# A change to a kernel

A Trainium2 kernel in Tile for eight cores. Each change is traced through the code before it is run; then its result is given, and at the end why.

## The inputs

From the reference program:

~~~python
kernel_name = 'mk_sandwich_d1_jaxref_r4_6e304d'
~~~

The reference program's inputs, by name, type and shape, before any split over the cores:

~~~text
L0_attn_x: bfloat16 [8, 1024, 256]
L0_attn_norm_w: bfloat16 [256]
L0_attn_in_proj_w: bfloat16 [256, 1024]
L0_attn_conv_w: bfloat16 [512, 1, 4]
L0_attn_conv_b: bfloat16 [512]
L0_attn_A_log: bfloat16 [512, 16]
L0_attn_D: bfloat16 [512]
L0_attn_x_proj_w: bfloat16 [512, 33]
L0_attn_dt_proj_w: bfloat16 [1, 512]
L0_attn_dt_proj_b: bfloat16 [512]
L0_attn_out_proj_w: bfloat16 [512, 256]
L0_ffn_gate_weight: bfloat16 [16, 256]
L0_ffn_e_bias: bfloat16 [16]
L0_ffn_gate_proj: bfloat16 [16, 128, 256]
L0_ffn_up_proj: bfloat16 [16, 128, 256]
L0_ffn_down_proj: bfloat16 [16, 256, 128]
~~~

## The kernel

This version passes the check below.

~~~python
import concourse.bass as bass
import concourse.tile as tile
from concourse import mybir
from contextlib import ExitStack
bf = mybir.dt.bfloat16
f16 = mybir.dt.float16
f32 = mybir.dt.float32
u32 = mybir.dt.uint32
ALU = mybir.AluOpType
AF = mybir.ActivationFunctionType
ET = mybir.EngineType
NS = 16
CH = (128, 256, 256, 256, 128)
NCH = len(CH)
OFF = [sum(CH[:i]) for i in range(NCH)]
LOOK, LAG = 8, 4
DVE_C = ()
def wait(k):
    for _ in range(k):
        yield
def input_shard_spec():
    return {"L0_attn_x": (("core_a", "core_b", "hbm"), None, None)}
def kernel(tc, ins, outs):
    nc = tc.nc
    V, A, G, P = nc.vector, nc.scalar, nc.gpsimd, nc.tensor
    out = outs[0]
    x_in = ins["L0_attn_x"]
    with ExitStack() as es:
        cst = es.enter_context(tc.sbuf_pool(name="cst", bufs=1))
        ck = es.enter_context(tc.sbuf_pool(name="ck", bufs=2))
        c1 = es.enter_context(tc.sbuf_pool(name="c1", bufs=1))
        da = es.enter_context(tc.sbuf_pool(name="da", bufs=10))
        rot = es.enter_context(tc.sbuf_pool(name="rot", bufs=3))
        sm = es.enter_context(tc.sbuf_pool(name="sm", bufs=2))
        s1 = es.enter_context(tc.sbuf_pool(name="s1", bufs=1))
        dr = es.enter_context(tc.tile_pool(name="dr", bufs=2, space=bass.MemoryType.DRAM))
        p_ub = es.enter_context(tc.psum_pool(name="p_ub", bufs=3))
        p_y = es.enter_context(tc.psum_pool(name="p_y", bufs=1))
        p_mm = es.enter_context(tc.psum_pool(name="p_mm", bufs=2))
        p_acc = es.enter_context(tc.psum_pool(name="p_acc", bufs=2))
        es.enter_context(tc.manual_schedule(engines={ET.Activation, ET.PE, ET.DVE, ET.Pool}))
        x_sb = cst.tile([128, 8, 256], bf, name="x_sb")
        xv = x_in[0].rearrange("(b p) d -> p b d", p=128)
        w_raw = cst.tile([128, 2, 1024], bf, name="w_raw")
        wv = ins["L0_attn_in_proj_w"].rearrange("(k p) n -> p k n", p=128)
        nw = cst.tile([128, 2], bf, name="nw")
        cw = cst.tile([128, 4, 4], bf, name="cw")
        cbr = cst.tile([1, 512], bf, name="cbr")
        xp_r = cst.tile([128, 4, 33], bf, name="xp_r")
        dtwb = cst.tile([2, 512], bf, name="dtwb")
        al_r = cst.tile([128, 4, NS], bf, name="al_r")
        D_r = cst.tile([128, 4], bf, name="D_r")
        wo = cst.tile([128, 4, 256], bf, name="wo")
        eb = cst.tile([128, 16], bf, name="eb")
        nc.sync.dma_start(out=x_sb[:, 0:1], in_=xv[:, 0:1])
        nc.sync.dma_start(out=w_raw[:, :, 0:512], in_=wv[:, :, 0:512])
        with nc.allow_non_contiguous_dma(reason="small weights"):
            nc.gpsimd.dma_start(out=nw[:], in_=ins["L0_attn_norm_w"].rearrange("(k p) -> p k", p=128))
            nc.sync.dma_start(out=cw[:], in_=ins["L0_attn_conv_w"].rearrange("(b p) o k -> p b (o k)", p=128))
            nc.sync.dma_start(out=al_r[:], in_=ins["L0_attn_A_log"].rearrange("(b p) s -> p b s", p=128))
            nc.sync.dma_start(out=cbr[:], in_=ins["L0_attn_conv_b"].rearrange("(o n) -> o n", o=1))
            nc.sync.dma_start(out=xp_r[:], in_=ins["L0_attn_x_proj_w"].rearrange("(b p) n -> p b n", p=128))
            nc.sync.dma_start(out=dtwb[0:1, :], in_=ins["L0_attn_dt_proj_w"][:, :])
            nc.sync.dma_start(out=dtwb[1:2, :], in_=ins["L0_attn_dt_proj_b"].rearrange("(o n) -> o n", o=1))
            nc.sync.dma_start(out=w_raw[:, :, 512:1024], in_=wv[:, :, 512:1024])
            nc.sync.dma_start(out=D_r[:], in_=ins["L0_attn_D"].rearrange("(b p) -> p b", p=128))
        nc.sync.dma_start(out=x_sb[:, 1:8], in_=xv[:, 1:8])
        nc.sync.dma_start(out=wo[:], in_=ins["L0_attn_out_proj_w"].rearrange("(b p) n -> p b n", p=128))
        nc.sync.dma_start(out=eb[:], in_=ins["L0_ffn_e_bias"].rearrange("(o e) -> o e", o=1).to_broadcast([128, 16]))
        gwT = cst.tile([128, 2, 16], bf, name="gwT")
        gT = cst.tile([128, 2, 2048], bf, name="gT")
        uTw = cst.tile([128, 2, 2048], bf, name="uTw")
        dT = cst.tile([128, 1, 4096], bf, name="dT")
        def load_transposed():
            nc.sync.dma_start_transpose(out=gwT[:], in_=ins["L0_ffn_gate_weight"][:, :])
            nc.sync.dma_start_transpose(out=gT[:], in_=ins["L0_ffn_gate_proj"].rearrange("e i h -> (e i) h"))
            nc.sync.dma_start_transpose(out=uTw[:], in_=ins["L0_ffn_up_proj"].rearrange("e i h -> (e i) h"))
            nc.sync.dma_start_transpose(out=dT[:], in_=ins["L0_ffn_down_proj"].rearrange("e h i -> (e h) i"))
        ones = cst.tile([128, 128], f32, name="ones")
        V.memset(ones[:], 1.0)
        ones16 = cst.tile([1, 256], f16, name="ones16")
        V.memset(ones16[:], 1.0)
        mhalf = cst.tile([128, 4, 2], f32, name="mhalf")
        V.memset(mhalf[:], -0.5)
        def ident(name, dt):
            t = cst.tile([128, 128], dt, name=name)
            G.affine_select(t[:], ones[:], pattern=[[-1, 128]], compare_op=ALU.is_equal, fill=0.0, base=0, channel_multiplier=1)
            return t
        i16 = ident("i16", f16)
        ibf = ident("ibf", bf)
        i32 = ident("i32", f32)
        iota_i = cst.tile([128, 4, 16], u32, name="iota_i")
        G.iota(iota_i[:], pattern=[[0, 4], [1, 16]], base=0, channel_multiplier=0)
        iota_f = cst.tile([128, 4, 16], f32, name="iota_f")
        G.tensor_copy(iota_f[:], iota_i[:])
        Aneg = cst.tile([128, 4, NS], f32, name="Aneg")
        A.activation(Aneg[:], al_r[:], AF.Exp)
        xl = cst.tile([128, 8, 256], f16, name="xl")
        def ln1(b0, nj):
            stt = sm.tile([128, 2, 6], f32, name="stt")
            mv = sm.tile([128, 2, 2], f32, name="mv")
            rs = sm.tile([128, 2, 2], f32, name="rs")
            xn = sm.tile([128, 2, 256], f16, name="xn")
            for j in range(nj):
                V.bn_stats(stt[:, j], x_sb[:, b0 + j])
                yield
            for j in range(nj):
                V.bn_aggr(mv[:, j], stt[:, j])
            yield
            V.tensor_scalar(rs[:, 0:nj, 0], mv[:, 0:nj, 1], 1e-5, None, op0=ALU.add)
            V.tensor_scalar(rs[:, 0:nj, 1], mv[:, 0:nj, 1], 1.0 + 1e-6, 1e-11, op0=ALU.mult, op1=ALU.add)
            yield
            G.tensor_tensor(rs[:, 0:nj], rs[:, 0:nj], mhalf[:, 0:nj], op=ALU.pow)
            yield from wait(3)
            for j in range(nj):
                V.tensor_scalar(xn[:, j], x_sb[:, b0 + j], mv[:, j, 0:1], rs[:, j, 1:2], op0=ALU.subtract, op1=ALU.mult)
            yield
            for j in range(nj):
                V.tensor_scalar(xl[:, b0 + j], x_sb[:, b0 + j], mv[:, j, 0:1], rs[:, j, 0:1], op0=ALU.subtract, op1=ALU.mult)
            return xn
        def run(g):
            try:
                while True:
                    next(g)
            except StopIteration as e:
                return e.value
        xn0 = run(ln1(0, 1))
        w_in = cst.tile([128, 2, 1024], f16, name="w_in")
        for k in range(2):
            V.tensor_scalar(w_in[:, k, 0:512], w_raw[:, k, 0:512], nw[:, k:k + 1], None, op0=ALU.mult)
        cdiag = cst.tile([128, 4, 4, 128], f16, name="cdiag")
        for b in range(4):
            for k in range(4):
                V.tensor_scalar(cdiag[:, b, k], i16[:], cw[:, b, k:k + 1], None, op0=ALU.mult)
        for k in range(2):
            V.tensor_scalar(w_in[:, k, 512:1024], w_raw[:, k, 512:1024], nw[:, k:k + 1], None, op0=ALU.mult)
        xp = cst.tile([128, 4, 64], f16, name="xp")
        G.memset(xp[:], 0.0)
        G.tensor_copy(xp[:, :, 0:1], xp_r[:, :, 0:1])
        G.tensor_copy(xp[:, :, 32:64], xp_r[:, :, 1:33])
        V.tensor_scalar(Aneg[:], Aneg[:], -1.0, None, op0=ALU.mult)
        ddiag = cst.tile([128, 4, 128], f16, name="ddiag")
        for b in range(4):
            V.tensor_scalar(ddiag[:, b], i16[:], D_r[:, b:b + 1], None, op0=ALU.mult)
        st = cst.tile([128, 4, NS], f32, name="st")
        hist = cst.tile([128, 4, 3], f16, name="hist")
        V.memset(hist[:], 0.0)
        ctx = [dict() for _ in range(NCH)]
        hold = [False]
        def pre(c):
            d = ctx[c]
            T = CH[c]
            nj, nb, o = T // 128, 512 // T, OFF[c] // 128
            nh = 4 // nb
            xn = xn0
            if c > 0:
                xn = yield from ln1(o, nj)
                yield from wait(3)
            xnT = c1.tile([128, 2, 256], f16, name="xnT")
            pT = p_mm.tile([128, 2, 256], f16, name="pT", tag="mm")
            for j in range(nj):
                for k in range(2):
                    P.transpose(pT[:, k, 128 * j:128 * j + 128], xn[:, j, 128 * k:128 * k + 128], i16[:])
            A.copy(xnT[:, :, 0:T], pT[:, :, 0:T])
            yield from wait(2)
            xb = c1.tile([128, 4, 259], f16, name="xb")
            G.tensor_copy(xb[:, :, 0:3], hist[:])
            for h in range(nh):
                ps = p_mm.tile([128, nb, T], f32, name="ps_in", tag="mm")
                for i in range(nb):
                    b = nb * h + i
                    for k in range(2):
                        P.matmul(ps[:, i], lhsT=w_in[:, k, 128 * b:128 * b + 128], rhs=xnT[:, k, 0:T], start=(k == 0), stop=(k == 1))
                (V.tensor_copy if c == 0 else A.copy)(xb[:, nb * h:nb * h + nb, 3:3 + T], ps[:])
                yield
            yield
            if c + 1 < NCH:
                G.tensor_copy(hist[:], xb[:, :, T:T + 3])
            xc = ck.tile([128, 4, T], f16, name="xc")
            zs = ck.tile([128, 4, T], f16, name="zs")
            def conv(h):
                ps = p_mm.tile([128, nb, T], f32, name="ps_cv", tag="mm")
                for i in range(nb):
                    b = nb * h + i
                    for k in range(4):
                        P.matmul(ps[:, i], lhsT=cdiag[:, b, k], rhs=xb[:, b, k:k + T], start=(k == 0), stop=False)
                    P.matmul(ps[:, i], lhsT=cbr[:, 128 * b:128 * b + 128], rhs=ones16[:, 0:T], start=False, stop=True)
                return ps
            def zmm(h):
                ps = p_mm.tile([128, nb, T], f32, name="ps_z", tag="mm")
                for i in range(nb):
                    b = nb * h + i
                    for k in range(2):
                        P.matmul(ps[:, i], lhsT=w_in[:, k, 512 + 128 * b:640 + 128 * b], rhs=xnT[:, k, 0:T], start=(k == 0), stop=(k == 1))
                return ps
            cv = []
            for h in range(nh):
                cv.append(conv(h))
                yield
            hold[0] = True
            for h in range(nh):
                A.activation(xc[:, nb * h:nb * h + nb], cv[h][:], AF.Silu)
            for h in range(nh):
                ps = zmm(h)
                A.activation(zs[:, nb * h:nb * h + nb], ps[:], AF.Silu)
            hold[0] = False
            yield from wait(2)
            xd_p = p_mm.tile([64, T], f32, name="xd_p", tag="mm")
            for b in range(4):
                P.matmul(xd_p[:], lhsT=xp[:, b], rhs=xc[:, b], start=(b == 0), stop=(b == 3))
            xd = ck.tile([64, T], f16, name="xd")
            A.activation(xd[:], xd_p[:], AF.Identity, bias=i32[0:64, 1:2])
            c_dr = dr.tile([16, T], f16, name="c_dr")
            nc.sync.dma_start(out=c_dr[:], in_=xd[48:64, :])
            Cb = ck.tile([128, NS, T], f16, name="Cb")
            for q in range(2):
                nc.sync.dma_start(out=Cb[:, 8 * q:8 * q + 8], in_=c_dr[8 * q:8 * q + 8].unsqueeze(0).to_broadcast([128, 8, T]))
            xdT_p = p_mm.tile([128, nj, 16], f32, name="xdT_p", tag="mm")
            for j in range(nj):
                for b in range(4):
                    P.matmul(xdT_p[:, j], lhsT=xc[:, b, 128 * j:128 * j + 128], rhs=xp[:, b, 32:48], start=(b == 0), stop=(b == 3))
            yield
            BT = ck.tile([128, nj, NS], f16, name="BT")
            V.tensor_copy(BT[:], xdT_p[:])
            yield
            dt = ck.tile([128, 4, T], f32, name="dt")
            u = c1.tile([128, 4, T], f16, name="u")
            bd = ck.tile([128, nj, NS, 128], f16, name="bd")
            def mkbd(q):
                for j in range(nj):
                    G.affine_select(
                        bd[:, j, 8 * q:8 * q + 8], BT[:, j, 8 * q:8 * q + 8].unsqueeze(2).to_broadcast([128, 8, 128]),
                        pattern=[[0, 8], [-1, 128]], compare_op=ALU.is_equal, fill=0.0, base=0, channel_multiplier=1,
                    )
                    if c > 0:
                        yield
            dps = []
            for h in range(nh):
                ps = p_mm.tile([128, nb, T], f32, name="ps_dt", tag="mm")
                for i in range(nb):
                    b = nb * h + i
                    P.matmul(ps[:, i], lhsT=dtwb[:, 128 * b:128 * b + 128], rhs=xd[0:2, :], start=True, stop=True)
                dps.append(ps)
            for h in range(nh):
                A.activation(dt[:, nb * h:nb * h + nb], dps[h][:], AF.Softplus)
            d["dt"] = dt
            yield from mkbd(0)
            for h in range(nh):
                (V if c == 0 else G).tensor_tensor(u[:, nb * h:nb * h + nb], dt[:, nb * h:nb * h + nb], xc[:, nb * h:nb * h + nb], op=ALU.mult)
                yield
            yield from mkbd(1)
            yield from wait(3)
            uT = ck.tile([128, nj, 512], f16, name="uT")
            for j in range(nj):
                pu = p_mm.tile([128, 512], f16, name="pu", tag="mm")
                for b in range(4):
                    P.transpose(pu[:, 128 * b:128 * b + 128], u[:, b, 128 * j:128 * j + 128], i16[:])
                if c == 0:
                    V.tensor_copy(uT[:, j], pu[:])
                else:
                    A.copy(uT[:, j], pu[:])
                yield
            d.update(bd=bd, Cb=Cb, xc=xc, zs=zs, uT=uT)
        ticks = []
        for c in range(NCH):
            sp = 512 // CH[c]
            for b in range(4):
                for s0 in range(0, NS, sp):
                    ticks.append((c, b, s0, sp))
        NT = len(ticks)
        ubs, das, hts, hcs = {}, {}, {}, {}
        yp2 = p_y.tile([128, 2, 256], f32, name="yp2")
        def emit_ub(n):
            c, b, s0, sp = ticks[n]
            d = ctx[c]
            T = CH[c]
            ub = p_ub.tile([128, sp, T], f32, name="ub")
            for j in range(T // 128):
                P.matmul(ub[:, :, 128 * j:128 * j + 128], lhsT=d["uT"][:, j, 128 * b:128 * b + 128], rhs=d["bd"][:, j, s0:s0 + sp], start=True, stop=True)
            ubs[n] = ub
        def emit_exp(n):
            c, b, s0, sp = ticks[n]
            T = CH[c]
            das[n] = da.tile([128, sp, T], f16, name="dA")
            for i in range(sp):
                A.activation(das[n][:, i], ctx[c]["dt"][:, b], AF.Exp, scale=Aneg[:, b, s0 + i:s0 + i + 1])
        def emit_scan(n, half):
            c, b, s0, sp = ticks[n]
            T = CH[c]
            gi = s0 // sp % 2
            if gi == 0 and half == 0:
                hts[0] = rot.tile([128, 2 * sp, T], bf, name="h", tag="h", bufs=4)
            h = hts[0]
            for i in range(sp // 2 * half, sp // 2 * (half + 1)):
                s = s0 + i
                init = 0.0 if c == 0 else st[:, b, s:s + 1]
                V.tensor_tensor_scan(h[:, gi * sp + i], das[n][:, i], ubs[n][:, i], init, op0=ALU.mult, op1=ALU.add)
            if half == 0:
                return
            ubs.pop(n)
            das.pop(n)
            if gi == 1:
                g0 = s0 - sp
                hc = rot.tile([128, 2 * sp, T], bf, name="hc", tag="hc")
                eng = V if (b, g0 // 4) in DVE_C else G
                eng.tensor_tensor(hc[:], h[:], ctx[c]["Cb"][:, g0:g0 + 2 * sp], op=ALU.mult)
                hcs[n] = hc
                if c + 1 < NCH:
                    V.tensor_copy(st[:, b, g0:g0 + 2 * sp], h[:, :, T - 1])
        def emit_y(n):
            if n not in hcs:
                return
            c, b, s0, sp = ticks[n]
            d = ctx[c]
            T = CH[c]
            if s0 == sp:
                P.matmul(yp2[:, b % 2, 0:T], lhsT=ddiag[:, b], rhs=d["xc"][:, b], start=True, stop=False)
            hc = hcs.pop(n)
            last = s0 + sp == NS
            for i in range(2 * sp):
                P.matmul(yp2[:, b % 2, 0:T], lhsT=ibf[:], rhs=hc[:, i], start=False, stop=(last and i == 2 * sp - 1))
            return (c, b) if last else None
        def emit_yz(cb):
            if cb is None:
                return
            c, b = cb
            d = ctx[c]
            if b == 0:
                d["yz"] = ck.tile([128, 4, CH[c]], bf, name="yz")
            V.tensor_tensor(d["yz"][:, b], yp2[:, b % 2, 0:CH[c]], d["zs"][:, b], op=ALU.mult)
            if b == 3:
                d["y_done"] = True
        def stats(dst, src):
            stt = sm.tile([128, 6], f32, name="stt2")
            V.bn_stats(stt[:], src)
            V.bn_aggr(dst, stt[:])
        def rstd(mv, nj):
            r = sm.tile([128, 2], f32, name="rstd")
            V.tensor_scalar(r[:, 0:nj], mv[:, 0:nj, 1], 1e-5, None, op0=ALU.add)
            yield
            G.tensor_tensor(r[:, 0:nj], r[:, 0:nj], mhalf[:, 0, 0:nj], op=ALU.pow)
            yield from wait(3)
            return r
        def unit_a(c):
            d = ctx[c]
            T = CH[c]
            nj, o = T // 128, OFF[c] // 128
            while "y_done" not in d:
                yield
            yield
            yz = d["yz"]
            mv = sm.tile([128, 2, 2], f32, name="mv_o")
            x1 = sm.tile([128, nj, 256], f32, name="x1")
            xf = s1.tile([128, nj, 256], f32, name="xf")
            po = p_acc.tile([128, nj, 256], f32, name="po", tag="acc")
            for j in range(nj):
                P.matmul(po[:, j], lhsT=i16[:], rhs=xl[:, o + j], start=True, stop=False)
                for b in range(4):
                    P.matmul(po[:, j], lhsT=yz[:, b, 128 * j:128 * j + 128], rhs=wo[:, b], start=False, stop=(b == 3))
            yield from wait(2)
            for j in range(nj):
                stats(mv[:, j], po[:, j])
                yield
            r = yield from rstd(mv, nj)
            mv2 = sm.tile([128, 2, 2], f32, name="mv_o2")
            for j in range(nj):
                V.scalar_tensor_tensor(x1[:, j], po[:, j], r[:, j:j + 1], x_sb[:, o + j], op0=ALU.mult, op1=ALU.add)
                yield
            for j in range(nj):
                stats(mv2[:, j], x1[:, j])
                yield
            r2 = yield from rstd(mv2, nj)
            m1 = sm.tile([128, 2], f32, name="m1")
            G.tensor_tensor(m1[:, 0:nj], mv[:, 0:nj, 0], r[:, 0:nj], op=ALU.mult)
            m2 = sm.tile([128, 2], f32, name="m2")
            for j in range(nj):
                V.scalar_tensor_tensor(m2[:, j:j + 1], mv2[:, j, 0:1], -1.0, r2[:, j:j + 1], op0=ALU.mult, op1=ALU.mult)
            yield from wait(2)
            hl = s1.tile([128, 2, nj, 256], bf, name="hl")
            for j in range(nj):
                A.activation(xf[:, j], x1[:, j], AF.Identity, scale=r2[:, j:j + 1], bias=m2[:, j:j + 1])
            A.copy(hl[:, 0], xf[:])
            yield from wait(2)
            (V if c == NCH - 1 else G).tensor_tensor(hl[:, 1], xf[:], hl[:, 0], op=ALU.subtract)
            yield from wait(4)
            xfT = sm.tile([128, 2, 2, T], bf, name="xfT")
            pT = p_mm.tile([128, 2, 2, T], bf, name="pTf", tag="mm")
            for q in range(2):
                for j in range(nj):
                    for k in range(2):
                        P.transpose(pT[:, q, k, 128 * j:128 * j + 128], hl[:, q, j, 128 * k:128 * k + 128], ibf[:])
            A.copy(xfT[:], pT[:])
            d.update(x1=x1, xfT=xfT, m1=m1)
            yield from wait(2)
        def unit_b(c):
            d = ctx[c]
            T = CH[c]
            nj = T // 128
            while "xfT" not in d:
                yield
            xfT = d["xfT"]
            yield from wait(1)
            pl = p_mm.tile([128, nj, 16], f32, name="pl", tag="mm")
            for j in range(nj):
                n = 0
                for q in range(2):
                    for k in range(2):
                        P.matmul(pl[:, j], lhsT=xfT[:, q, k, 128 * j:128 * j + 128], rhs=gwT[:, k], start=(n == 0), stop=(n == 3))
                        n += 1
            while hold[0]:
                yield
            sc = sm.tile([128, nj, 16], f32, name="sc")
            A.activation(sc[:], pl[:], AF.Exp, scale=-1.0)
            yield from wait(4)
            V.tensor_scalar(sc[:], sc[:], 1.0, None, op0=ALU.add)
            yield
            V.reciprocal(sc[:], sc[:])
            yield
            sf = sm.tile([128, nj, 16], f32, name="sf")
            V.tensor_tensor(sf[:], sc[:], eb[:].unsqueeze(1).to_broadcast([128, nj, 16]), op=ALU.add)
            yield
            sv = sf[:].rearrange("p j (g a c) -> p (j g) a c", a=2, c=2)
            mx = sm.tile([128, 4 * nj, 2], f32, name="mx")
            su = sm.tile([128, 4 * nj, 2], f32, name="su")
            V.tensor_tensor(mx[:], sv[:, :, :, 0], sv[:, :, :, 1], op=ALU.max)
            V.tensor_tensor(su[:], sv[:, :, :, 0], sv[:, :, :, 1], op=ALU.add)
            gs = sm.tile([128, nj, 8], f32, name="gs")
            V.memset(gs[:], -1e30)
            yield
            gv = gs[:, :, 0:4]
            mxj = mx[:].rearrange("p (j g) a -> p j g a", j=nj)
            suj = su[:].rearrange("p (j g) a -> p j g a", j=nj)
            V.tensor_tensor(gv, mxj[:, :, :, 0], mxj[:, :, :, 1], op=ALU.add)
            yield
            V.tensor_tensor(gv, gv, suj[:, :, :, 0], op=ALU.max)
            yield
            V.tensor_tensor(gv, gv, suj[:, :, :, 1], op=ALU.max)
            yield
            g8 = sm.tile([128, nj, 8], f32, name="g8")
            gi = sm.tile([128, nj, 8], u32, name="gi")
            gif = sm.tile([128, nj, 2], f32, name="gif")
            for j in range(nj):
                V.max(g8[:, j], gs[:, j])
            yield
            for j in range(nj):
                V.max_index(gi[:, j], g8[:, j], gs[:, j])
            yield
            V.tensor_copy(gif[:], gi[:, :, 0:2])
            yield
            gm = sm.tile([128, nj, 2, 4], f32, name="gm")
            for j in range(nj):
                V.tensor_tensor(gm[:, j], iota_f[:, 0:2, 0:4], gif[:, j].unsqueeze(2).to_broadcast([128, 2, 4]), op=ALU.is_equal)
            yield
            gmm = sm.tile([128, nj, 4], f32, name="gmm")
            V.tensor_tensor(gmm[:], gm[:, :, 0], gm[:, :, 1], op=ALU.add)
            yield
            tm = sm.tile([128, nj, 16], f32, name="tm")
            V.tensor_tensor(
                tm[:].rearrange("p j (g a) -> p j g a", g=4), sf[:].rearrange("p j (g a) -> p j g a", g=4),
                gmm[:].unsqueeze(3).to_broadcast([128, nj, 4, 4]), op=ALU.mult)
            yield
            t8 = sm.tile([128, nj, 8], f32, name="t8")
            ti = sm.tile([128, nj, 8], u32, name="ti")
            tif = sm.tile([128, nj, 4], f32, name="tif")
            for j in range(nj):
                V.max(t8[:, j], tm[:, j])
            yield
            for j in range(nj):
                V.max_index(ti[:, j], t8[:, j], tm[:, j])
            yield
            V.tensor_copy(tif[:], ti[:, :, 0:4])
            yield
            oh = sm.tile([128, nj, 4, 16], f32, name="oh")
            for j in range(nj):
                V.tensor_tensor(oh[:, j], iota_f[:], tif[:, j].unsqueeze(2).to_broadcast([128, 4, 16]), op=ALU.is_equal)
            yield
            o2 = sm.tile([128, nj, 2, 16], f32, name="o2")
            V.tensor_tensor(o2[:], oh[:, :, 0:2], oh[:, :, 2:4], op=ALU.add)
            yield
            ws = sm.tile([128, nj, 16], f32, name="ws")
            V.tensor_tensor(ws[:], o2[:, :, 0], o2[:, :, 1], op=ALU.add)
            yield
            V.tensor_tensor(ws[:], ws[:], sc[:], op=ALU.mult)
            yield
            den = sm.tile([128, nj], f32, name="den")
            V.reduce_sum(den[:], ws[:], axis=mybir.AxisListType.X)
            yield
            V.tensor_scalar(den[:], den[:], 1e-20, None, op0=ALU.add)
            yield
            V.reciprocal(den[:], den[:])
            yield
            V.tensor_tensor(ws[:], ws[:], den[:].unsqueeze(2).to_broadcast([128, nj, 16]), op=ALU.mult)
            yield from wait(3)
            pc = p_mm.tile([16, T], f32, name="pc", tag="mm")
            for j in range(nj):
                P.transpose(pc[:, 128 * j:128 * j + 128], ws[:, j], i32[:])
            yield from wait(2)
            cT = sm.tile([16, T], bf, name="cT")
            V.tensor_copy(cT[:], pc[:])
            cd = dr.tile([16, T], bf, name="cd")
            nc.sync.dma_start(out=cd[:], in_=cT[:])
            while c > 0 and "m_done" not in ctx[c - 1]:
                yield
            cB = s1.tile([128, 16, T], bf, name="cB")
            nc.sync.dma_start(out=cB[:], in_=cd[:].unsqueeze(0).to_broadcast([128, 16, T]))
            d["cB"] = cB
        def unit_m(c):
            d = ctx[c]
            T = CH[c]
            nj, ep = T // 128, 512 // T
            nt = 16 // ep
            last_c = c == NCH - 1
            while "xfT" not in d:
                yield
            xfT = d["xfT"]
            yield
            s = rot.tile([128, 16, T], bf, name="s_act", tag="s_act", bufs=2)
            def half(w, e0):
                p = p_mm.tile([128, ep, T], f32, name="pgu", tag="mm")
                for i in range(ep):
                    for k in range(2):
                        P.matmul(p[:, i], lhsT=w[:, k, 128 * (e0 + i):128 * (e0 + i) + 128], rhs=xfT[:, 0, k], start=(k == 0), stop=(k == 1))
                return p
            while hold[0]:
                yield
            hold[0] = True
            pg = half(gT, 0)
            yield
            for t in range(nt):
                A.activation(s[:, ep * t:ep * t + ep], pg[:], AF.Silu)
                if t + 1 < nt:
                    pg = half(gT, ep * (t + 1))
                    yield
            hold[0] = False
            n_a = n_a2 = n_dn = 0
            acc = None
            age = []
            pu = None
            step = 0
            while n_dn < nt:
                if n_a < nt:
                    if pu is not None:
                        sl = s[:, ep * n_a:ep * n_a + ep]
                        V.tensor_tensor(sl, sl, pu[:], op=ALU.mult)
                        n_a += 1
                        pu = None
                    if n_a < nt:
                        pu = half(uTw, ep * n_a)
                if n_a2 < n_a and "cB" in d and (last_c or step % 2 == 0):
                    sl = s[:, ep * n_a2:ep * n_a2 + ep]
                    (V if last_c else G).tensor_tensor(sl, sl, d["cB"][:, ep * n_a2:ep * n_a2 + ep], op=ALU.mult)
                    n_a2 += 1
                    age.append(step)
                if age and (step - age[0] >= (1 if last_c else 6)):
                    age.pop(0)
                    if acc is None:
                        acc = p_acc.tile([128, nj, 256], f32, name="acc", tag="acc")
                    for e in range(ep * n_dn, ep * n_dn + ep):
                        for j in range(nj):
                            P.matmul(acc[:, j], lhsT=s[:, e, 128 * j:128 * j + 128], rhs=dT[:, 0, 256 * e:256 * e + 256], start=(e == 0 and j == 0), stop=(e == 15), skip_group_check=True)
                    n_dn += 1
                step += 1
                yield
            d["m_done"] = True
            yield from wait(2)
            x1 = d["x1"]
            o = OFF[c]
            mv3 = sm.tile([128, 2, 2], f32, name="mv3")
            for j in range(nj):
                stats(mv3[:, j], acc[:, j])
                yield
            r3 = yield from rstd(mv3, nj)
            m3 = sm.tile([128, 2], f32, name="m3")
            V.tensor_tensor(m3[:, 0:nj], mv3[:, 0:nj, 0], r3[:, 0:nj], op=ALU.mult)
            tt = sm.tile([128, nj, 256], f32, name="tt")
            V.scalar_tensor_tensor(tt[:, 0], acc[:, 0], r3[:, 0:1], x1[:, 0], op0=ALU.mult, op1=ALU.add)
            yield
            V.tensor_tensor(m3[:, 0:nj], m3[:, 0:nj], d["m1"][:, 0:nj], op=ALU.add)
            if nj == 2:
                V.scalar_tensor_tensor(tt[:, 1], acc[:, 1], r3[:, 1:2], x1[:, 1], op0=ALU.mult, op1=ALU.add)
            yield
            fin = sm.tile([128, nj, 256], bf, name="fin")
            for j in range(nj):
                V.tensor_scalar(fin[:, j], tt[:, j], m3[:, j:j + 1], None, op0=ALU.subtract)
            yield
            every = s1.tile([128, 8, nj * 256], bf, name="every")
            with tc.collective(replica_groups=[list(range(8))], shared_outs=[every[:]], sems=1) as cc:
                (recv,) = cc.sems
                cc.remote_dma_broadcast_einops(every[:], fin[:].rearrange("p a b -> p (a b)"), remote_sem=recv, repeat="R p f -> S p R f")
                cc.wait_inc(recv, 16, acquire=[every[:]])
            ov = out[:, o:o + T, :].rearrange("r (b p) d -> p r b d", p=128)
            for j in range(nj):
                nc.sync.dma_start(out=ov[:, :, j], in_=every[:, :, 256 * j:256 * j + 256])
        run(pre(0))
        load_transposed()
        lists = [[pre(c) for c in range(1, NCH)], [unit_a(c) for c in range(NCH)], [unit_b(c) for c in range(NCH)], [unit_m(c) for c in range(NCH)]]
        cur = [0]
        npre = [1]
        def adv(i):
            if lists[i]:
                try:
                    next(lists[i][0])
                except StopIteration:
                    lists[i].pop(0)
                    if i == 0:
                        npre[0] += 1
        def need(c, key):
            while key not in ctx[c]:
                adv(0)
        n_exp = n_ub = 0
        def exps(upto):
            nonlocal n_exp
            while n_exp <= min(upto, NT - 1):
                c = ticks[n_exp][0]
                need(c, "dt")
                emit_exp(n_exp)
                n_exp += 1
        def ubs_upto(upto):
            nonlocal n_ub
            while n_ub <= min(upto, NT - 1):
                need(ticks[n_ub][0], "uT")
                emit_ub(n_ub)
                n_ub += 1
        def background(c):
            for _ in range(2 if c == 0 else 1):
                if npre[0] == c + 1:
                    adv(0)
            for i in (1, 2, 3):
                adv(i)
        for n in range(NT):
            c = ticks[n][0]
            for half_ in range(2):
                if not hold[0]:
                    exps(n + LOOK)
                else:
                    exps(n + 1)
                if half_ == 0:
                    ubs_upto(n + 2)
                    cb = emit_y(n - LAG)
                emit_scan(n, half_)
                if half_ == 1:
                    emit_yz(cb)
                background(c)
        for n in range(NT - LAG, NT):
            emit_yz(emit_y(n))
        while any(lists[1:]):
            for i in (1, 2, 3):
                adv(i)
~~~

## The check

Each version is built for the chip and then run in the instruction-level simulator with its race detector on. The run must end, and the outputs must be finite and agree with the reference within bounds. A version can fail by a data race, a semaphore race, a deadlock, NaN or inf, wrong values, a read of memory that it has not written, or a refusal by the build. The simulator fills memory that was never written with NaN and refuses most reads of bytes that still belong to an earlier tile. Tile gives a tile its slot at its first write; tiles of one tag take their slots in the order in which the code first writes them, while other ready work may be reordered; a deadlock over slots is found when the kernel is built.

## Change 1, to the kernel above

~~~diff
--- before.py
+++ after.py
@@ -13,7 +13,8 @@
 CH = (128, 256, 256, 256, 128)
 NCH = len(CH)
 OFF = [sum(CH[:i]) for i in range(NCH)]
-LOOK, LAG = 8, 4
+LOOK, LAG = 10, 6
+NB = LOOK + 2
 DVE_C = ()
 def wait(k):
     for _ in range(k):
@@ -29,7 +30,6 @@
         cst = es.enter_context(tc.sbuf_pool(name="cst", bufs=1))
         ck = es.enter_context(tc.sbuf_pool(name="ck", bufs=2))
         c1 = es.enter_context(tc.sbuf_pool(name="c1", bufs=1))
-        da = es.enter_context(tc.sbuf_pool(name="da", bufs=10))
         rot = es.enter_context(tc.sbuf_pool(name="rot", bufs=3))
         sm = es.enter_context(tc.sbuf_pool(name="sm", bufs=2))
         s1 = es.enter_context(tc.sbuf_pool(name="s1", bufs=1))
@@ -142,10 +142,14 @@
         ddiag = cst.tile([128, 4, 128], f16, name="ddiag")
         for b in range(4):
             V.tensor_scalar(ddiag[:, b], i16[:], D_r[:, b:b + 1], None, op0=ALU.mult)
-        st = cst.tile([128, 4, NS], f32, name="st")
+        st = cst.tile([128, 4, NS], bf, name="st")
+        dA = cst.tile([128, NB, 512], f16, name="dA")
+        G.memset(dA[:], 0.0)
         hist = cst.tile([128, 4, 3], f16, name="hist")
         V.memset(hist[:], 0.0)
         ctx = [dict() for _ in range(NCH)]
+        tail = [False]
+        phase = [0]
         hold = [False]
         def pre(c):
             d = ctx[c]
@@ -193,22 +197,26 @@
                     for k in range(2):
                         P.matmul(ps[:, i], lhsT=w_in[:, k, 512 + 128 * b:640 + 128 * b], rhs=xnT[:, k, 0:T], start=(k == 0), stop=(k == 1))
                 return ps
-            cv = []
-            for h in range(nh):
-                cv.append(conv(h))
-                yield
+            g = None
+            if c >= 2:
+                while "xfT" not in ctx[c - 2]:
+                    yield
+                g = g_phase(c - 2)
             hold[0] = True
             for h in range(nh):
-                A.activation(xc[:, nb * h:nb * h + nb], cv[h][:], AF.Silu)
+                ps = conv(h)
+                A.activation(xc[:, nb * h:nb * h + nb], ps[:], AF.Silu)
+            yield
             for h in range(nh):
                 ps = zmm(h)
                 A.activation(zs[:, nb * h:nb * h + nb], ps[:], AF.Silu)
-            hold[0] = False
-            yield from wait(2)
+            yield
             xd_p = p_mm.tile([64, T], f32, name="xd_p", tag="mm")
             for b in range(4):
                 P.matmul(xd_p[:], lhsT=xp[:, b], rhs=xc[:, b], start=(b == 0), stop=(b == 3))
             xd = ck.tile([64, T], f16, name="xd")
+            if g is not None:
+                next(g)
             A.activation(xd[:], xd_p[:], AF.Identity, bias=i32[0:64, 1:2])
             c_dr = dr.tile([16, T], f16, name="c_dr")
             nc.sync.dma_start(out=c_dr[:], in_=xd[48:64, :])
@@ -219,10 +227,12 @@
             for j in range(nj):
                 for b in range(4):
                     P.matmul(xdT_p[:, j], lhsT=xc[:, b, 128 * j:128 * j + 128], rhs=xp[:, b, 32:48], start=(b == 0), stop=(b == 3))
-            yield
             BT = ck.tile([128, nj, NS], f16, name="BT")
-            V.tensor_copy(BT[:], xdT_p[:])
-            yield
+            A.copy(BT[:], xdT_p[:])
+            if g is not None:
+                yield from g
+            else:
+                yield
             dt = ck.tile([128, 4, T], f32, name="dt")
             u = c1.tile([128, 4, T], f16, name="u")
             bd = ck.tile([128, nj, NS, 128], f16, name="bd")
@@ -234,15 +244,18 @@
                     )
                     if c > 0:
                         yield
-            dps = []
             for h in range(nh):
                 ps = p_mm.tile([128, nb, T], f32, name="ps_dt", tag="mm")
                 for i in range(nb):
                     b = nb * h + i
                     P.matmul(ps[:, i], lhsT=dtwb[:, 128 * b:128 * b + 128], rhs=xd[0:2, :], start=True, stop=True)
-                dps.append(ps)
-            for h in range(nh):
-                A.activation(dt[:, nb * h:nb * h + nb], dps[h][:], AF.Softplus)
+                A.activation(dt[:, nb * h:nb * h + nb], ps[:], AF.Softplus)
+            if c > 0:
+                d["dA0"] = ck.tile([128, 4, NS], f32, name="dA0")
+                V.tensor_tensor(d["dA0"][:], Aneg[:], dt[:, :, 0:1].to_broadcast([128, 4, NS]), op=ALU.mult)
+                A.activation(d["dA0"][:], d["dA0"][:], AF.Exp)
+                d["w"] = ck.tile([128, 4, NS], bf, name="w")
+            hold[0] = False
             d["dt"] = dt
             yield from mkbd(0)
             for h in range(nh):
@@ -268,40 +281,41 @@
                 for s0 in range(0, NS, sp):
                     ticks.append((c, b, s0, sp))
         NT = len(ticks)
-        ubs, das, hts, hcs = {}, {}, {}, {}
+        ubs, hts, hcs = {}, {}, {}
         yp2 = p_y.tile([128, 2, 256], f32, name="yp2")
         def emit_ub(n):
             c, b, s0, sp = ticks[n]
             d = ctx[c]
             T = CH[c]
+            if s0 == 0 and c > 0:
+                V.tensor_tensor(d["w"][:, b], d["dA0"][:, b], st[:, b], op=ALU.mult)
             ub = p_ub.tile([128, sp, T], f32, name="ub")
             for j in range(T // 128):
-                P.matmul(ub[:, :, 128 * j:128 * j + 128], lhsT=d["uT"][:, j, 128 * b:128 * b + 128], rhs=d["bd"][:, j, s0:s0 + sp], start=True, stop=True)
+                P.matmul(ub[:, :, 128 * j:128 * j + 128], lhsT=d["uT"][:, j, 128 * b:128 * b + 128], rhs=d["bd"][:, j, s0:s0 + sp], start=True, stop=(c == 0), skip_group_check=True)
+            if c > 0:
+                P.matmul(ub[:, :, 0], lhsT=ibf[:], rhs=d["w"][:, b, s0:s0 + sp], start=False, stop=True, skip_group_check=True)
             ubs[n] = ub
         def emit_exp(n):
             c, b, s0, sp = ticks[n]
             T = CH[c]
-            das[n] = da.tile([128, sp, T], f16, name="dA")
+            t = dA[:, n % NB].rearrange("p (s t) -> p s t", s=sp)
+            if c > 0 and T < CH[c - 1] and n - ticks.index((c, 0, 0, sp)) < NB:
+                G.memset(t[:, :, 0], 0.0)
             for i in range(sp):
-                A.activation(das[n][:, i], ctx[c]["dt"][:, b], AF.Exp, scale=Aneg[:, b, s0 + i:s0 + i + 1])
-        def emit_scan(n, half):
+                A.activation(t[:, i, 1:T], ctx[c]["dt"][:, b, 1:T], AF.Exp, scale=Aneg[:, b, s0 + i:s0 + i + 1])
+        def emit_scan(n):
             c, b, s0, sp = ticks[n]
             T = CH[c]
             gi = s0 // sp % 2
-            if gi == 0 and half == 0:
+            if gi == 0:
                 hts[0] = rot.tile([128, 2 * sp, T], bf, name="h", tag="h", bufs=4)
             h = hts[0]
-            for i in range(sp // 2 * half, sp // 2 * (half + 1)):
-                s = s0 + i
-                init = 0.0 if c == 0 else st[:, b, s:s + 1]
-                V.tensor_tensor_scan(h[:, gi * sp + i], das[n][:, i], ubs[n][:, i], init, op0=ALU.mult, op1=ALU.add)
-            if half == 0:
-                return
-            ubs.pop(n)
-            das.pop(n)
+            V.tensor_tensor_scan(
+                h[:, gi * sp:gi * sp + sp].rearrange("p s t -> p (s t)"), dA[:, n % NB], ubs.pop(n)[:].rearrange("p s t -> p (s t)"),
+                0.0, op0=ALU.mult, op1=ALU.add)
             if gi == 1:
                 g0 = s0 - sp
-                hc = rot.tile([128, 2 * sp, T], bf, name="hc", tag="hc")
+                hc = rot.tile([128, 2 * sp, T], bf, name="hc", tag="hc", bufs=4)
                 eng = V if (b, g0 // 4) in DVE_C else G
                 eng.tensor_tensor(hc[:], h[:], ctx[c]["Cb"][:, g0:g0 + 2 * sp], op=ALU.mult)
                 hcs[n] = hc
@@ -400,6 +414,8 @@
                 yield
             xfT = d["xfT"]
             yield from wait(1)
+            while hold[0]:
+                yield
             pl = p_mm.tile([128, nj, 16], f32, name="pl", tag="mm")
             for j in range(nj):
                 n = 0
@@ -407,8 +423,6 @@
                     for k in range(2):
                         P.matmul(pl[:, j], lhsT=xfT[:, q, k, 128 * j:128 * j + 128], rhs=gwT[:, k], start=(n == 0), stop=(n == 3))
                         n += 1
-            while hold[0]:
-                yield
             sc = sm.tile([128, nj, 16], f32, name="sc")
             A.activation(sc[:], pl[:], AF.Exp, scale=-1.0)
             yield from wait(4)
@@ -494,9 +508,8 @@
             pc = p_mm.tile([16, T], f32, name="pc", tag="mm")
             for j in range(nj):
                 P.transpose(pc[:, 128 * j:128 * j + 128], ws[:, j], i32[:])
-            yield from wait(2)
             cT = sm.tile([16, T], bf, name="cT")
-            V.tensor_copy(cT[:], pc[:])
+            A.copy(cT[:], pc[:])
             cd = dr.tile([16, T], bf, name="cd")
             nc.sync.dma_start(out=cd[:], in_=cT[:])
             while c > 0 and "m_done" not in ctx[c - 1]:
@@ -504,34 +517,41 @@
             cB = s1.tile([128, 16, T], bf, name="cB")
             nc.sync.dma_start(out=cB[:], in_=cd[:].unsqueeze(0).to_broadcast([128, 16, T]))
             d["cB"] = cB
+        def half(c, w, e0):
+            T = CH[c]
+            ep = 512 // T
+            p = p_mm.tile([128, ep, T], f32, name="pgu", tag="mm")
+            for i in range(ep):
+                for k in range(2):
+                    P.matmul(p[:, i], lhsT=w[:, k, 128 * (e0 + i):128 * (e0 + i) + 128], rhs=ctx[c]["xfT"][:, 0, k], start=(k == 0), stop=(k == 1))
+            return p
+        def g_phase(c):
+            d = ctx[c]
+            T = CH[c]
+            ep = 512 // T
+            s = rot.tile([128, 16, T], bf, name="s_act", tag="s_act", bufs=2)
+            for e in range(0, 16, ep):
+                pg = half(c, gT, e)
+                A.activation(s[:, e:e + ep], pg[:], AF.Silu)
+                yield
+            d["s"] = s
         def unit_m(c):
             d = ctx[c]
             T = CH[c]
             nj, ep = T // 128, 512 // T
             nt = 16 // ep
-            last_c = c == NCH - 1
             while "xfT" not in d:
                 yield
-            xfT = d["xfT"]
-            yield
-            s = rot.tile([128, 16, T], bf, name="s_act", tag="s_act", bufs=2)
-            def half(w, e0):
-                p = p_mm.tile([128, ep, T], f32, name="pgu", tag="mm")
-                for i in range(ep):
-                    for k in range(2):
-                        P.matmul(p[:, i], lhsT=w[:, k, 128 * (e0 + i):128 * (e0 + i) + 128], rhs=xfT[:, 0, k], start=(k == 0), stop=(k == 1))
-                return p
-            while hold[0]:
-                yield
-            hold[0] = True
-            pg = half(gT, 0)
-            yield
-            for t in range(nt):
-                A.activation(s[:, ep * t:ep * t + ep], pg[:], AF.Silu)
-                if t + 1 < nt:
-                    pg = half(gT, ep * (t + 1))
+            if c + 2 < NCH:
+                while "s" not in d:
                     yield
-            hold[0] = False
+            else:
+                while hold[0]:
+                    yield
+                hold[0] = True
+                yield from g_phase(c)
+                hold[0] = False
+            s = d["s"]
             n_a = n_a2 = n_dn = 0
             acc = None
             age = []
@@ -539,19 +559,19 @@
             step = 0
             while n_dn < nt:
                 if n_a < nt:
-                    if pu is not None:
+                    if pu is not None and phase[0] == 1:
                         sl = s[:, ep * n_a:ep * n_a + ep]
                         V.tensor_tensor(sl, sl, pu[:], op=ALU.mult)
                         n_a += 1
                         pu = None
-                    if n_a < nt:
-                        pu = half(uTw, ep * n_a)
-                if n_a2 < n_a and "cB" in d and (last_c or step % 2 == 0):
+                    if n_a < nt and phase[0] == 0:
+                        pu = half(c, uTw, ep * n_a)
+                if n_a2 < n_a and "cB" in d and (tail[0] or step % 2 == 0):
                     sl = s[:, ep * n_a2:ep * n_a2 + ep]
-                    (V if last_c else G).tensor_tensor(sl, sl, d["cB"][:, ep * n_a2:ep * n_a2 + ep], op=ALU.mult)
+                    (V if tail[0] else G).tensor_tensor(sl, sl, d["cB"][:, ep * n_a2:ep * n_a2 + ep], op=ALU.mult)
                     n_a2 += 1
                     age.append(step)
-                if age and (step - age[0] >= (1 if last_c else 6)):
+                if age and (step - age[0] >= (1 if tail[0] else 6)):
                     age.pop(0)
                     if acc is None:
                         acc = p_acc.tile([128, nj, 256], f32, name="acc", tag="acc")
@@ -607,12 +627,13 @@
         def need(c, key):
             while key not in ctx[c]:
                 adv(0)
+                for i in (1, 2, 3):
+                    adv(i)
         n_exp = n_ub = 0
         def exps(upto):
             nonlocal n_exp
             while n_exp <= min(upto, NT - 1):
-                c = ticks[n_exp][0]
-                need(c, "dt")
+                need(ticks[n_exp][0], "dt")
                 emit_exp(n_exp)
                 n_exp += 1
         def ubs_upto(upto):
@@ -621,28 +642,29 @@
                 need(ticks[n_ub][0], "uT")
                 emit_ub(n_ub)
                 n_ub += 1
-        def background(c):
-            for _ in range(2 if c == 0 else 1):
-                if npre[0] == c + 1:
-                    adv(0)
-            for i in (1, 2, 3):
-                adv(i)
         for n in range(NT):
             c = ticks[n][0]
-            for half_ in range(2):
-                if not hold[0]:
-                    exps(n + LOOK)
-                else:
-                    exps(n + 1)
-                if half_ == 0:
-                    ubs_upto(n + 2)
-                    cb = emit_y(n - LAG)
-                emit_scan(n, half_)
-                if half_ == 1:
-                    emit_yz(cb)
-                background(c)
+            if not hold[0]:
+                exps(n + LOOK)
+            else:
+                exps(n + 1)
+            ubs_upto(n + 2)
+            cb = emit_y(n - LAG)
+            for order in ((2, 0, 1, 3), (3, 2, 1, 0)):
+                for i in order:
+                    if i > 0 or npre[0] == c + 1:
+                        adv(i)
+                        if i == 0 and c == 0:
+                            adv(i)
+                phase[0] ^= 1
+                if phase[0]:
+                    emit_scan(n)
+            emit_yz(cb)
+        tail[0] = True
         for n in range(NT - LAG, NT):
             emit_yz(emit_y(n))
         while any(lists[1:]):
-            for i in (1, 2, 3):
-                adv(i)
+            for order in ((2, 1, 3), (3, 2, 1)):
+                for i in order:
+                    adv(i)
+                phase[0] ^= 1
~~~

### Trace

1. The hunks, in order.
 - `LOOK, LAG = 10, 6`, `NB = 12`; pool `da` is removed.
 - `st` becomes bf16. A fixed `dA` [128, 12, 512] f16 is zeroed by Pool. `tail` and `phase` are new.
 - `pre`: conv tiles are read at once, `pre(c>=2)` waits for `xfT` of c-2 and interleaves `g_phase(c-2)`, `BT` goes through ScalarE, and `dA0` and `w` (tags in `ck`) are new.
 - `emit_ub` adds a matmul into column 0 of each state. `emit_exp` skips column 0. `emit_scan` is one 512-long scan; `hc` gets bufs=4.
 - `unit_b`: the hold moves before `pl`, and `cT` goes through ScalarE.
 - `half` and `g_phase` are hoisted. In `unit_m`, `pu` is written in phase 0 and read in phase 1.
 - `need` advances all lists; the tick loop and the tail toggle `phase`.

2. SBUF, in bytes per partition with tiles padded to 32: `cst` 66592 (`dA` 12288 included), `ck` 2 x 29632 = 59264, `c1` 5152, `rot` 8192 + 8192 + 16384 = 32768, `sm` 2 x 11008 = 22016, `s1` 20480. The total is 206272 against about 208 KiB. It fits by about 6,500. PSUM stays at 3 + 1 + 2 + 2 = 8 banks.

3. `dA` reuse. Tick n emits exps up to n+10, so slot (n+10)%12 was last read by scan n-2, already emitted. At n=0 slots 0..10 are filled. In chunk 0 (sp=4) zeros sit at 0, 128, 256, 384. Chunk 1 (sp=2) writes 1..255 and 257..511, leaving 0 and 256 zero. Chunk 4 returns to T=128, where columns 128 and 384 hold old exps; `n - ticks.index((c, 0, 0, sp)) < NB` clears them for the first 12 ticks, one per slot. Every column is written before a scan reads it. Closed.

4. Scan operands. `dA[:, n % NB]` is [128, 512] in SBUF and `ub` is one contiguous 2 KiB bank, so only one input comes from PSUM. A zero multiplier at each state's column 0 resets the recurrence; the carry must therefore come in through `ub`.

5. Does `w` read the right state? `if s0 == 0 and c > 0` multiplies `dA0[:, b]` by `st[:, b]`, emitted two ticks ahead of scan (c, b, 0). `st[:, b]` was last written by chunk c-1's scans of block b, at least three blocks earlier, and is rewritten only by later scans of (c, b). Right, and VectorE emission has that order.

6. Can `pu` hold an "mm" slot in a cycle? Phase 0 runs (2,0,1,3), so `pu` is allocated last. Then only `emit_scan` comes, and phase 1 begins with list 3, which reads it. In `need`, at phase 0, `unit_m` rewrites `pu` repeatedly; the superseded copies have no later reader, so they free after their writes. The final phase-0 copy is always the newest. All other "mm" tiles have a ScalarE read emitted directly after them. The tail's (2,1,3), (3,2,1) keeps the pattern, with phase 0 on entry. Closed.

7. Does `while "xfT" not in ctx[c - 2]` hang? `y_done` of chunk 0 comes at n=21, while dt of chunk 2 is demanded at n=38. `need` advances list 1, so `unit_a(0)` can finish. Chunk 1 ends at n=53 against a demand at 70, and chunk 2 at 85 against 102. `unit_b` waiting on `hold[0]` does not stop `pre`. No loop in the emission.

8. Slot rings. `s_act` of chunk 2 is written in `pre(4)` near tick 99, after `unit_m(0)` has ended. `x1` has two slots, so `x1(4)` needs the last read of `x1(2)`. `unit_a(3)` needs about 28 advances from tick 118, leaving 8 in the tail; `x1(4)` is first written near tail advance 17. `unit_m(2)` has its `cB` near tick 119, finishes its groups near tail advance 4 and reads `x1(2)` near 14. The margin is small, but the read comes first by this estimate. With LAG=6, three `hc` tiles live in four slots.

9. The new accumulation. For T=256, `ub` is [128, 2, 256] f32, exactly one bank. The lines are `for j in range(T // 128)`: `P.matmul(ub[:, :, 128 * j:128 * j + 128], ... start=True, stop=(c == 0), skip_group_check=True)`, then `P.matmul(ub[:, :, 0], lhsT=ibf[:], rhs=d["w"][...], start=False, ...)`. What do the written-bits hold when the last one lands?
 - j=0 with start clears the bank and sets bits on columns 0..127 and 256..383.
 - j=1 with start clears the whole bank again and sets only 128..255 and 384..511. The Trainium skill's PSUM page says that `first_mm` clears bits over the whole 2 KiB bank on the written quadrants, while leaving the data.
 - The `w` matmul addresses columns 0 and 256, whose bits are now clear, so it overwrites instead of adding.

10. Is that harmless? Column 0 should be u·B + w; it becomes w alone. The input of tokens 128, 384 and 640 is lost for all 16 states and all four blocks, and later tokens inherit the loss through the scan. In chunk 4 (T=128) there is a single j, so its bits survive and the add works. Chunk 0 has no `w`. The `acc` loop uses `start=(e == 0 and j == 0)`, which matches the bank-wide rule, whereas `emit_ub` starts every j. `skip_group_check=True` asks that the group not be checked, so no refusal is expected.

11. How visible is it? The skip term `ddiag` and the residual `xl` remain, so the lost term is a fraction of three rows per shard and of the rows decaying after them. The weight scales in the reference program and the bounds are not printed. A router choice may also flip on those rows. Whether the bounds catch it cannot be computed here.

12. Weighing. Space, slots, ordering and zero columns close. The lost addition at the first column of chunks 1, 2 and 3 is certain on every schedule, finite and unflagged. It is the only fault found; the doubt is its size against the bounds. The forecast is wrong values.

Verdict before the run: it gives wrong values (chance of passing: 40 in 100).

### Result

The version deadlocked.

~~~text
concourse.bass_interp.DeadlockException: Deadlock detected!
Tile rstd_1600 (needed by I-1601, InstTensorScalarPtr from kernel.py::353) is waiting for a slot of tag 'rstd' (without tag= or offset=, a tile's tag is its name) of pool 'sm' (bufs=2); all of that tag's slots are held by rstd_1529, rstd_1595.
Tile ub_1622 (needed by I-1623, InstMatmult from kernel.py::294) is waiting for a slot of tag 'ub' (without tag= or offset=, a tile's tag is its name) of pool 'p_ub' (bufs=3); all of that tag's slots are held by ub_1566, ub_1588, ub_1604.
If the tiles on a line above must be live at the same time, raise bufs= for their tag or give some of them another tag.
Core 0, ins I-1612, InstTensorTensor from kernel.py::355 deadlocked waiting for instruction I-1601, InstTensorScalarPtr from kernel.py::353 to complete in instruction I-1612
Core 0, ins I-1613, InstTensorScalarPtr from kernel.py::313 deadlocked waiting for instruction I-1601, InstTensorScalarPtr from kernel.py::353 to start in instruction I-1613
Core 0, ins I-1615, InstTensorTensor from kernel.py::320 deadlocked waiting for instruction I-1613, InstTensorScalarPtr from kernel.py::313 to complete in instruction I-1615
Core 0, ins I-1615, InstTensorTensor from kernel.py::320 deadlocked waiting for instruction I-1612, InstTensorTensor from kernel.py::355 to start in instruction I-1615
Core 0, ins I-1616, InstTensorCopy from kernel.py::323 deadlocked waiting for instruction I-1613, InstTensorScalarPtr from kernel.py::313 to complete in instruction I-1616
Core 0, ins I-1618, InstTensorTensor from kernel.py::344 deadlocked waiting for instruction I-1616, InstTensorCopy from kernel.py::323 to start in instruction I-1618
Core 0, ins I-1621, InstTensorTensor from kernel.py::291 deadlocked waiting for instruction I-1618, InstTensorTensor from kernel.py::344 to start in instruction I-1621
[cut]
~~~

## Trying a fix

The message says `rstd_1600` finds both `rstd` slots held by `rstd_1529` and `rstd_1595`; `ub_1622` waits for scans stuck behind it. The list is cut. Recounted, `unit_a(1)` writes `r` at tick 56. At tick 60, phase 0, `unit_m(0)` writes `r3`; phase 1 asks for `r2`, likely 1529, 1595 and 1600. `r` is still owed to `m1`, emitted after `r2`. The reads of `r3` stand behind I-1601 on VectorE. The retimed units set this off: `unit_b(0)` stands in `while hold[0]` while `pre(2)` holds it, so `cB` and with it `r3` come late. A repair must supply three live slots: each unit runs serially, so `r`, `r2`, `r3` are the maximum. `rstd` is the one place serving all three. Step 9's separate fault needs mending too: the start at j=1 clears the bits the `w` addition needs.

~~~diff
--- before.py
+++ after.py
@@ -292,5 +292,5 @@
             ub = p_ub.tile([128, sp, T], f32, name="ub")
             for j in range(T // 128):
-                P.matmul(ub[:, :, 128 * j:128 * j + 128], lhsT=d["uT"][:, j, 128 * b:128 * b + 128], rhs=d["bd"][:, j, s0:s0 + sp], start=True, stop=(c == 0), skip_group_check=True)
+                P.matmul(ub[:, :, 128 * j:128 * j + 128], lhsT=d["uT"][:, j, 128 * b:128 * b + 128], rhs=d["bd"][:, j, s0:s0 + sp], start=(j == 0), stop=(c == 0), skip_group_check=True)
             if c > 0:
                 P.matmul(ub[:, :, 0], lhsT=ibf[:], rhs=d["w"][:, b, s0:s0 + sp], start=False, stop=True, skip_group_check=True)
@@ -350,5 +350,5 @@
             V.bn_aggr(dst, stt[:])
         def rstd(mv, nj):
-            r = sm.tile([128, 2], f32, name="rstd")
+            r = sm.tile([128, 2], f32, name="rstd", tag="rstd", bufs=3)
             V.tensor_scalar(r[:, 0:nj], mv[:, 0:nj, 1], 1e-5, None, op0=ALU.add)
             yield
~~~

With three slots `r2` need not wait for later reads of `r` or `r3`; the third slot costs 32 bytes, total 206304 of about 208 KiB. With one start per `ub` bank, j=1 overwrites clear columns and leaves columns 0 and 256 marked, so `w` adds. The remaining risk is `x1`: by recount `unit_m(2)` reads it near tail advance 12 and `unit_a(4)` writes near 17. A further hidden ring or a rounding effect of the bf16 carry is possible, but passing is likelier. Chance of passing: 73 in 100.

The patched version passed the check.

The run confirms that the `rstd` deadlock is gone. It does not test the `emit_ub` hunk alone, prove the naming of the three tiles, or show the patched version on a chip. The third slot cures the fault, adds no order and gives up only 32 bytes. "the one place serving all three" is too strong: a separate tag at the `r3` call in `unit_m` would also leave two live tiles per tag. Nor must a repair supply three slots: `m1` reads only `mv` and `r`, so with its line placed before the second `rstd` call, `r` is free for `r2` and two slots suffice at this point (not run).

## Why change 1 failed

A tag needs as many slots as its tiles can be live together, from first write to last emitted reader, when `manual_schedule` fixes each engine's order. With fewer, the new tile waits for a reader, and the build deadlocks where that reader stands behind the new tile's write, in an engine's order or through data. Both slots were so held: the reads of `r3` stand behind I-1601 on VectorE, and `m1` stands on Pool behind the `pow` that needs I-1601. A reader on another engine that does not stand behind the new tile's write, in an engine's order or through data, would have freed its slot. The message and the stated slot behaviour give this rule. In the passing kernel the same lines stood; likely only the spacing of the two units protected them (not run).

The second fault is the one of step 9, with the PSUM page's rule: where groups are open together in one bank on the same quadrants, at most one start, and that on the first matmul issued there.

On a chip. The build stops while the instructions are being ordered, so no program exists and nothing reaches a chip.

The trace in hindsight. Step 8 went wrong, and with it the claim of step 12 that slots close. It checked `s_act`, `x1` and `hc` and then stopped, never listing `r = sm.tile([128, 2], f32, name="rstd")`, which `unit_a` and `unit_m` share. The diff had moved the Silu phase of chunks 0 to 2 out of `unit_m` into `pre` and changed the advance order. Three calls of `rstd` against bufs=2, with `r` read at `m1` after `r2`, show the risk in the printed code; advancing the lists shows the overlap.

Step 6 is also too broad: in chunk 0, `ps_in` and the transposed `pu` are read by VectorE, not ScalarE, and from chunk 2 on `next(g)` writes and reads a `pgu` tile between `xd_p` and its read.

The verdict of wrong values was not what the run showed: the deadlock came first. The patched version mends that line together with the slots, and its pass does not say whether the check would have caught the loss.

To carry over. When a change shifts the relative timing of interleaved generators, list every tag that more than one of them writes, and compare its bufs with the tiles live together, from first write to last reader in each engine's fixed order. Where there are fewer slots than live tiles, see whether a reader that must free one stands behind the new tile's write.
